# A change to a kernel

A Trainium2 kernel in raw Bass. Each change is traced through the code before it is run; then its result is given, and at the end why.

## The kernel

This version passes the check below. Parts that the changes do not touch are left out, as marked.

~~~python
from contextlib import ExitStack
import concourse.bass as bass
from concourse import mybir
P = 128
# ... lines 5 to 10 stand in the diff
RMAX = bass.bass_isa.ReduceOp.max
MAGIC = 12582912.0
BIG = 3.0e38
HEADS, TOP_K_RATIO = 4, 0.3
LN_EPS, RMS_EPS, Q_EPS = 1e-5, 1e-6, 1e-5
def build(nc, x, ctx_h, Wq, Wk, gamma_raw, w_gate, w_up, w_down, out):
    B, N, D = x.shape
    DM = ctx_h.shape[2]
    F = w_gate.shape[0]
    NT = N // P
    KD = D // P
    NU = F // 512
    KF = F // P
    TILES = B * NT
    GROUP = 2048
    K_TOP = max(1, int(N * TOP_K_RATIO))
    SIM_SCALE = 1.0 / (float(DM // HEADS) ** 0.5 * HEADS)
# ... lines 28 to 33 stand in the diff
        def sb(name, shape, dt=F32):
            return stack.enter_context(nc.sbuf_tensor(name, shape, dt))
        def ps(name, shape, dt=F32):
            return stack.enter_context(nc.psum_tensor(name, shape, dt))
        def sem(name):
            return stack.enter_context(nc.semaphore(name))
        X = sb("X", [P, B, NT, D])
        C = sb("C", [P, B, NT, DM])
        WgT = sb("WgT", [P, F // P, KD, P], BF16)
        WuT = sb("WuT", [P, F // P, KD, P], BF16)
        WdT = sb("WdT", [P, KF, D], BF16)
        identf = sb("identf", [P, P])
        onesf = sb("onesf", [P, P])
        wqk = sb("wqk", [P, 2, DM])
        M = sb("M", [P, DM])
        iota8 = sb("iota8", [P, 8])
        halfc = sb("halfc", [P, 8])
        gam = sb("gam", [P, 8])
        wsum = sb("wsum", [P, 3, 4])
        wm = sb("wm", [P, 3])
        ws = sb("ws", [P, 3])
        S0 = sb("S0", [P, 4 * GROUP])
        S1 = sb("S1", [P, 4 * GROUP])
        wq_b = sb("wq_b", [P, 2, GROUP], BF16)
# ... lines 58 to 74 stand in the diff
        mvx = sb("mvx", [P, NT, 2])
# ... lines 76 to 92 stand in the diff
        hsc = sb("hsc", [P, 8])
        qh = sb("qh", [P, 4])
        dh = sb("dh", [P, 4])
        G = [ps(f"G{k}", [P, 512]) for k in range(2)]
        U = [ps(f"U{k}", [P, 512]) for k in range(2)]
        DN = ps("DN", [P, 512])
# ... lines 99 to 104 stand in the diff
        s_xin = [sem(f"s_xin{k}") for k in range(B)]
        s_win = [[sem(f"s_win{w}_{g}") for g in range(4)] for w in range(3)]
        s_const = sem("s_const")
# ... lines 108 to 114 stand in the diff
        s_msb = sem("s_msb")
# ... lines 116 to 118 left out
        hT_ready = sem("hT_ready")
        gt_psum = sem("gt_psum")
        GT_ready = sem("GT_ready")
        sim_psum = sem("sim_psum")
        sim_ready = sem("sim_ready")
# ... lines 124 to 131 stand in the diff
        miss_ready = sem("miss_ready")
# ... lines 133 to 136 left out
        x1_ready = sem("x1_ready")
# ... lines 138 to 143 stand in the diff
        xqT_ready = [sem(f"xqT_ready{k}") for k in range(NT)]
        g_psum = sem("g_psum")
        u_psum = sem("u_psum")
        silu_done = sem("silu_done")
        mul_done = sem("mul_done")
        ssh_ready = sem("ssh_ready")
        amh_ready = sem("amh_ready")
        hcoef = sem("hcoef")
# ... lines 152 to 155 left out
        final_done = sem("final_done")
# ... lines 157 to 162 stand in the diff
            sp.dma_start(wqk[:, 0, :], Wq).then_inc(s_small, 16)
            sp.dma_start(wqk[:, 1, :], Wk).then_inc(s_small, 16)
            sp.dma_start(gam[:, 0:1], gamma_raw.to_broadcast([P, 1])).then_inc(s_small, 16)
            sp.dma_start(X[:, 0], x[0].rearrange("(t p) d -> p t d", p=P)).then_inc(s_xin[0], 16)
            for w, src in ((0, w_gate), (1, w_up)):
                for g in range(4):
                    sp.dma_start(STAGE[w][:, g * GROUP:(g + 1) * GROUP].rearrange("p (c d) -> p c d", d=D),
                                 src[g * 512:(g + 1) * 512, :].rearrange("(c p) d -> p c d", p=P)
                                 ).then_inc(s_win[w][g], 16)
            for k in range(1, B):
                sp.dma_start(X[:, k], x[k].rearrange("(t p) d -> p t d", p=P)).then_inc(s_xin[k], 16)
            n = 0
            for w, dst in ((0, WgT), (1, WuT), (2, None)):
                for g in range(4):
                    sp.wait_ge(s_wq, n + 1)
                    if n >= 1:
                        sp.wait_ge(s_wtg[(n - 1) % 2], 16 * ((n - 1) // 2 + 1))
                    if w < 2:
                        o = dst[:, 4 * g:4 * g + 4].rearrange("p c k m -> p (c k) m")
                    else:
                        o = WdT[:, :, g * P:(g + 1) * P]
                    sp.dma_start_transpose(o, wq_b[:, n % 2, :]).then_inc(s_wtg[n % 2], 16)
                    if w == 0:
                        sp.dma_start(S0[:, g * GROUP:(g + 1) * GROUP],
                                     w_down[g * P:(g + 1) * P, :]).then_inc(s_win[2][g], 16)
                    n += 1
            def xq(a):
                for j in range(NT):
                    sp.wait_ge(qx_ready, NT * a + j + 1)
                    if a:
                        sp.wait_ge(u_psum, NU * (NT * (a - 1) + j + 1))
                    sp.dma_start_transpose(xqT[:, j], qx[:, j, :]).then_inc(xqT_ready[j], 16)
            def store(i):
                sp.wait_ge(final_done, i + 1)
                b, t = divmod(i, NT)
                sp.dma_start(out[b, t * P:(t + 1) * P, :], X[:, b, t, :]).then_inc(s_out, 16)
            xq(0)
            for i in range(TILES):
                if i % NT == NT - 1 and i + 1 < TILES:
                    xq(i // NT + 1)
                sp.wait_ge(hq_ready, i + 1)
# ... lines 204 to 208 left out
            store(TILES - 2)
            store(TILES - 1)
            sp.wait_ge(s_out, 16 * TILES)
        @block.tensor
        def _(pe):
            def pre(a):
                if a:
                    pe.wait_ge(sim_ready, NT * a)
                for j in range(NT):
                    last = nc.tensor.transpose(AT[:, j * P:(j + 1) * P], C[:, a, j, :], identf[:, :])
# ... lines 219 to 253 stand in the diff
                u = NU * i + n
                if n == 0:
                    pe.wait_ge(xqT_ready[t], 16 * (b + 1))
                if u >= 2:
                    pe.wait_ge(silu_done, u - 1)
                for k in range(KD):
                    last = nc.tensor.matmul(G[u % 2][:, :], xqT[:, t, k, :], WgT[:, 4 * n:4 * n + 4, k, :],
                                            start=(k == 0), stop=(k == KD - 1))
                last.then_inc(g_psum, 1)
                if u >= 2:
                    pe.wait_ge(mul_done, u - 1)
# ... lines 265 to 267 left out
                last.then_inc(u_psum, 1)
            def down(i):
# ... lines 270 to 272 left out
                for k in range(KF):
                    last = nc.tensor.matmul(DN[:, :], hqT[:, i % 2, k, :], WdT[:, k, :],
                                            start=(k == 0), stop=(k == KF - 1))
                last.then_inc(down_psum, 1)
            pe.wait_ge(s_small, 48)
            pe.wait_ge(s_const, 5)
            nc.tensor.matmul(TR[:, 0:DM], wqk[:, 0, :], wqk[:, 1, :], start=True, stop=True).then_inc(s_m, 1)
            pe.wait_ge(s_ctx, 16)
# ... lines 281 to 307 stand in the diff
        def _(act):
# ... lines 309 to 364 stand in the diff
                act.wait_ge(g_psum, u + 1)
                if n == 0:
                    act.wait_ge(xcoef, b + 1)
                if u >= 2:
                    act.wait_ge(mul_done, u - 1)
                A(sg[:, u % 2, :], G[u % 2][:, :], ACT.Silu, scale=gsc[:, b % 2, t:t + 1]).then_inc(silu_done, 1)
            def squares(i, half):
                act.wait_ge(mul_done, NU * i + 2 * half + 2)
                if i >= 4 and half == 0:
                    act.wait_ge(hcoef, i - 3)
                A(junk_a[:, 2 * (i % 2) + half, :], h[:, i % 2, half * 1024:(half + 1) * 1024], ACT.Square,
                  accum_out=ssh[:, i % 4, half:half + 1]).then_inc(ssh_ready, 1)
            def scale_h(i):
                act.wait_ge(hcoef, i + 1)
                if i:
# ... lines 380 to 397 stand in the diff
            A(M[:, :], TR[:, 0:DM], ACT.Copy, scale=SIM_SCALE).then_inc(s_msb, 1)
            evac_hT(0)
            evac_GT(0)
# ... lines 401 to 423 stand in the diff
                        squares(i - 1, 1)
                    if n == 2:
# ... lines 426 to 433 stand in the diff
        def _(dve):
            V = nc.vector
            def sim_stats(a, js):
                for j in js:
                    dve.wait_ge(sim_ready, NT * a + j + 1)
                    V.bn_stats(bns[:, j, :], sim[:, j, :])
                dve.drain()
                for j in js:
                    last = V.bn_aggr(mvs[:, j, :], bns[:, j, :])
                last.then_inc(simstat, 1)
            def x_stats(a, js):
                if js[0] == 0:
                    dve.wait_ge(s_xin[a], 16)
                for j in js:
                    V.bn_stats(bnx[:, j, :], X[:, a, j, :])
                dve.drain()
# ... lines 450 to 472 stand in the diff
                V.tensor_reduce(miss[:, 0:1], idx, AX.X, ALU.max, apply_absolute_value=True)
                dve.drain()
                V.tensor_scalar(miss[:, 1:2], miss[:, 0:1], 4.0, None, ALU.is_gt).then_inc(miss_ready, 1)
            def threshold(a):
                V.tensor_scalar(idx, c_fin, -1.0, float(K_TOP - 1), ALU.mult, ALU.add)
                dve.drain()
                V.tensor_scalar(idx, idx, 0.0, 7.0, ALU.max, ALU.min)
# ... lines 480 to 486 left out
            def masked(a):
                for j in range(NT):
                    dve.wait_ge(sig_ready, NT * a + j + 1)
                    V.scalar_tensor_tensor(sig[:, j, :], sim[:, j, :], thr[:, j:j + 1], sig[:, j, :],
                                           ALU.is_ge, ALU.mult).then_inc(a_ready, 1)
            def x1(a):
# ... lines 493 to 534 stand in the diff
                lo, hi, mid, c, up, dl, dr = (brk[:, k:k + 1] for k in range(7))
                with dve.If(missed != 0):
                    for j in range(NT):
                        V.tensor_reduce(lo, sim[:, j, :], AX.X, ALU.min)
                        V.tensor_reduce(hi, sim[:, j, :], AX.X, ALU.max)
                        V.tensor_reduce(dl, sim[:, j, :], AX.X, ALU.max, apply_absolute_value=True)
# ... lines 541 to 545 left out
                        with dve.Fori(0, BISECTIONS):
                            V.tensor_scalar(dl, lo, 0.5, None, ALU.mult)
                            dve.drain()
                            V.scalar_tensor_tensor(mid, hi, 0.5, dl, ALU.mult, ALU.add)
                            dve.drain()
                            V.tensor_scalar(mask[:, :], sim[:, j, :], mid, None, ALU.is_ge, ALU.add, accum_out=c)
                            dve.drain()
                            V.tensor_scalar(up, c, float(K_TOP), None, ALU.is_ge)
                            V.tensor_scalar(dr, c, float(K_TOP), None, ALU.is_lt)
                            dve.drain()
# ... lines 556 to 562 stand in the diff
                dve.wait_ge(silu_done, u + 1)
# ... lines 564 to 577 stand in the diff
                dve.wait_ge(down_psum, i + 1)
                dve.wait_ge(hcoef, i + 1)
                V.scalar_tensor_tensor(X[:, b, t, :], DN[:, :], dh[:, i % 4:i % 4 + 1], X[:, b, t, :],
                                       ALU.mult, ALU.add).then_inc(final_done, 1)
            def w_scale(w):
                dve.wait_ge(s_wtot, w + 1)
                V.tensor_reduce(wm[:, w:w + 1], DN[:, 0:4], AX.X, ALU.add)
                dve.drain()
# ... lines 586 to 595 stand in the diff
                                    ALU.add, ALU.min)
                    dve.drain()
# ... lines 598 to 626 stand in the diff
        def _(pool):
            G_ = nc.gpsimd
            rsq, root, recip = halfc[:, 0:1], halfc[:, 1:2], halfc[:, 2:3]
            def bc(col, n):
                return col.to_broadcast([P, n])
            G_.memset(identf[:, :], 0.0)
# ... lines 633 to 644 left out
            def sigmoids(a, js):
                for j in js:
                    pool.wait_ge(sim_ready, NT * a + j + 1)
                    G_.tensor_scalar(sig[:, j, :], sig[:, j, :], gam[:, 2:3], gam[:, 2:3],
                                     ALU.mult, ALU.add).then_inc(sig_ready, 1)
            def first_threshold(a):
                pool.wait_ge(simstat, 2 * a + 2)
# ... lines 652 to 670 stand in the diff
                    G_.tensor_scalar(thr_t, nthr, -1.0, 0.0, ALU.mult, ALU.add).then_inc(thr_dve, 1)
            def ln_coef(a):
                pool.wait_ge(xstat, 2 * a + 2)
                G_.tensor_scalar(lnc[:, 3, :], mvx[:, :, 1], LN_EPS, 1.0, ALU.add, ALU.mult)
                pool.drain()
                G_.tensor_tensor(lnc[:, 0, :], lnc[:, 3, :], bc(rsq, NT), ALU.pow)
                pool.drain()
                G_.tensor_scalar(lnc[:, 3, :], lnc[:, 0, :], gam[:, 3:4], 0.0, ALU.mult, ALU.add)
                pool.drain()
# ... lines 680 to 689 stand in the diff
                for j in range(NT):
# ... lines 691 to 809 stand in the diff
# ... lines 810 to 828 left out
~~~

## The check

Each version is built for the chip and then run in the instruction-level simulator with its race detector on. The run must end, and the outputs must be finite and agree with the reference within bounds. A version can fail by a data race, a semaphore race, a deadlock, NaN or inf, wrong values, a read of memory that it has not written, or a refusal by the build. The simulator fills memory that was never written with NaN and refuses most reads of bytes that still belong to an earlier tile.

## Change 1, to the kernel above

~~~diff
--- before.py
+++ after.py
@@ -5,6 +5,7 @@
 F32 = mybir.dt.float32
 BF16 = mybir.dt.bfloat16
 I32 = mybir.dt.int32
+I8 = mybir.dt.int8
 ALU = mybir.AluOpType
 ACT = mybir.ActivationFunctionType
 AX = mybir.AxisListType
@@ -28,6 +29,7 @@
     AIM = K_TOP - 4.5
     START_Z = 0.525
     STEPS = (1 / 170, 1 / 250, 1 / 250, 1 / 500)
+    LEAD = 4
     BISECTIONS = 300
     assert NT == 4 and DM == P and NU == 4 and N == D == 512
     with ExitStack() as stack:
@@ -58,17 +60,19 @@
         S0b = S0[:, :].bitcast(BF16)
         hq = S0b[:, 0:2 * F].rearrange("p (a f) -> p a f", a=2)
         hqT = S0b[:, 2 * F:4 * F].rearrange("p (a k m) -> p a k m", a=2, k=KF)
-        sg = S0[:, 2 * F:2 * F + 1024].rearrange("p (a f) -> p a f", a=2)
-        junk_a = S0b[:, 4 * F + 2048:6 * F + 2048].rearrange("p (a f) -> p a f", a=4)
+        junk_w = WdT[:, :, :].rearrange("p k d -> p (k d)").rearrange("p (g f) -> p g f", g=4)
         h = S1[:, 0:2 * F].rearrange("p (a f) -> p a f", a=2)
         yh = S1[:, 2 * F:3 * F]
-        hT = sb("hT", [P, 2, N])
-        GT = sb("GT", [P, 2, N])
+        sg = S1[:, 3 * F:3 * F + 1024].rearrange("p (a f) -> p a f", a=2)
+        junk_a = S1[:, 3 * F + 1024:4 * F].bitcast(I8).rearrange("p (a f) -> p a f", a=4)
+        hT = sb("hT", [P, N])
+        GT = sb("GT", [P, N])
         sim = sb("sim", [P, NT, N])
+        xc = sb("xc", [P, NT, N])
         sig = sb("sig", [P, NT, N])
         mask = sb("mask", [P, N])
         below = sb("below", [P, N])
-        junk_s = sb("junk_s", [P, NT, N], BF16)
+        junk_s = sb("junk_s", [P, NT, N], I8)
         qx = sb("qx", [P, NT, D], BF16)
         xqT = sb("xqT", [P, NT, KD, P], BF16)
         bnx = sb("bnx", [P, NT, 6])
@@ -76,17 +80,18 @@
         bns = sb("bns", [P, NT, 6])
         mvs = sb("mvs", [P, NT, 2])
         lnc = sb("lnc", [P, 4, NT])
-        srch = sb("srch", [P, 12, NT])
-        sd, nthr, thr_t, sdg2, sdg3, cs, cnt, step_t, c_fin, idx, thr, ptmp = (srch[:, k, :] for k in range(12))
+        srch = sb("srch", [P, 8, NT])
+        sd, nthr, thr_t, cs, c_fin, idx, thr, ptmp = (srch[:, k, :] for k in range(8))
         m8 = sb("m8", [P, NT, 8])
         pick = sb("pick", [P, NT, 8])
         miss = sb("miss", [P, 2])
         flag = sb("flag", [P, 2])
         brk = sb("brk", [P, 8])
         xs = sb("xs", [P, 12, NT])
-        sumx, nmean, ssx, amx, rs, rr, inv_x, t0_x, t1_x, qsx, xs_u1, xs_u2 = (xs[:, k, :] for k in range(12))
+        sumx, nmean, ssx, amx, var_x, rr, m_x, dx, inv_x, qsx, su_x = (xs[:, k, :] for k in range(11))
         gsc = sb("gsc", [P, 2, NT])
         usc = sb("usc", [P, 2, NT])
+        su2 = sb("su2", [P, 2, NT])
         ssh = sb("ssh", [P, 4, 2])
         am4 = sb("am4", [P, 4, NU])
         amh = sb("amh", [P, 4])
@@ -99,6 +104,7 @@
         AT = ps("AT", [P, 512])
         SIM = ps("SIM", [P, 512])
         TR = ps("TR", [P, 512])
+        TRB = [TR, SIM]
         SB = [SIM, AT]
         s_small = sem("s_small")
         s_ctx = sem("s_ctx")
@@ -108,7 +114,9 @@
         s_wabs = sem("s_wabs")
         s_wtot = sem("s_wtot")
         s_wscale = sem("s_wscale")
-        s_wy = sem("s_wy")
+        s_wy_act = sem("s_wy_act")
+        s_wy_pool = sem("s_wy_pool")
+        dve_step = sem("dve_step")
         s_wq = sem("s_wq")
         s_wtg = [sem(f"s_wtg{k}") for k in range(2)]
         s_m = sem("s_m")
@@ -124,8 +132,6 @@
         sig_ready = sem("sig_ready")
         xstat = sem("xstat")
         simstat = sem("simstat")
-        lncoef = sem("lncoef")
-        lnx_ready = sem("lnx_ready")
         thr_act = sem("thr_act")
         thr_dve = sem("thr_dve")
         cnt_act = sem("cnt_act")
@@ -138,6 +144,8 @@
         xc_ready = sem("xc_ready")
         ssx_ready = sem("ssx_ready")
         amx_ready = sem("amx_ready")
+        rr_ready = sem("rr_ready")
+        qsx_ready = sem("qsx_ready")
         xcoef = sem("xcoef")
         yx_ready = sem("yx_ready")
         qx_ready = sem("qx_ready")
@@ -157,6 +165,11 @@
         s_out = sem("s_out")
         STAGE = [S0, S1, S0]
         block = stack.enter_context(nc.Block())
+        def attention_slot(attn, slot):
+            for a in range(1, B):
+                k = slot + LEAD - NU * NT * (a - 1)
+                if LEAD <= k < NU * NT + LEAD or (a > 1 and 0 <= k < LEAD):
+                    attn(a, k)
         @block.sync
         def _(sp):
             sp.dma_start(C[:, :, :, :], ctx_h.rearrange("b (t p) d -> p b t d", p=P)).then_inc(s_ctx, 16)
@@ -219,35 +232,36 @@
                 last.then_inc(ctxT_psum, 1)
             def pre_g(a):
                 pe.wait_ge(hT_ready, a + 1)
-                nc.tensor.matmul(AT[:, :], M[:, :], hT[:, a % 2, :], start=True, stop=True).then_inc(gt_psum, 1)
+                nc.tensor.matmul(AT[:, :], M[:, :], hT[:, :], start=True, stop=True).then_inc(gt_psum, 1)
             def sims(a, js):
                 for j in js:
                     if j == js[0]:
                         pe.wait_ge(GT_ready, a + 1)
                     if j >= 2:
                         pe.wait_ge(sim_ready, NT * a + j - 1)
-                    elif a:
-                        pe.wait_ge(sim_ready, NT * a)
-                    nc.tensor.matmul(SB[j % 2][:, :], GT[:, a % 2, j * P:(j + 1) * P], hT[:, a % 2, :],
+                    elif a and j == 0:
+                        pe.wait_ge(x1_ready, NT * a)
+                    nc.tensor.matmul(SB[j % 2][:, :], GT[:, j * P:(j + 1) * P], hT[:, :],
                                      start=True, stop=True).then_inc(sim_psum, 1)
             def a_transposes(a):
                 pe.wait_ge(a_ready, NT * a + NT)
                 for j in range(NT):
-                    if NT * a + j:
-                        pe.wait_ge(x1_ready, NT * a + j)
+                    if NT * a + j >= 2:
+                        pe.wait_ge(x1_ready, NT * a + j - 1)
                     for s in range(NT):
-                        last = nc.tensor.transpose(TR[:, s * P:(s + 1) * P], sig[:, s, j * P:(j + 1) * P], identf[:, :])
+                        last = nc.tensor.transpose(TRB[j % 2][:, s * P:(s + 1) * P], sig[:, s, j * P:(j + 1) * P],
+                                                   identf[:, :])
                     last.then_inc(aT_psum, 1)
-            def attn(a, s):
-                if s == 0:
+            def attn(a, k):
+                if k == 0:
                     sims(a, (0, 1))
-                if s == 1:
+                elif k == 1:
                     sims(a, (2, 3))
-                if s == 8 and a + 1 < B:
+                elif k == 8 and a + 1 < B:
                     pre(a + 1)
-                if s == 9 and a + 1 < B:
+                elif k == 10 and a + 1 < B:
                     pre_g(a + 1)
-                if s == 14:
+                elif k == 15:
                     a_transposes(a)
             def gate_up(i, n):
                 b, t = divmod(i, NT)
@@ -281,27 +295,32 @@
             pre(0)
             pe.wait_ge(s_msb, 1)
             pre_g(0)
-            sims(0, (0, 1))
-            sims(0, (2, 3))
-            for w in range(3):
-                if w == 2:
-                    for s in range(2, 14):
-                        attn(0, s)
+            attn(0, 0)
+            attn(0, 1)
+            def w_total(w):
                 pe.wait_ge(s_wabs, 4 * (w + 1))
                 if w:
                     pe.wait_ge(s_wscale, w)
                 nc.tensor.matmul(DN[:, 0:4], onesf[:, :], wsum[:, w, :], start=True, stop=True).then_inc(s_wtot, 1)
-            attn(0, 14)
-            pe.wait_ge(s_wtg[0], 16 * 6)
-            pe.wait_ge(s_wtg[1], 16 * 6)
+            w_total(0)
+            w_total(1)
+            attn(0, 8)
+            attn(0, 10)
+            attn(0, 15)
+            attn(1, 0)
+            attn(1, 1)
+            w_total(2)
+            pe.wait_ge(s_wtg[0], 16 * 4)
+            pe.wait_ge(s_wtg[1], 16 * 4)
             for i in range(TILES):
-                b, t = divmod(i, NT)
                 for n in range(NU):
                     gate_up(i, n)
                     if n == 1 and i >= 2:
+                        if i == 2:
+                            pe.wait_ge(s_wtg[0], 16 * 6)
+                            pe.wait_ge(s_wtg[1], 16 * 6)
                         down(i - 2)
-                    if b + 1 < B:
-                        attn(b + 1, NU * t + n)
+                    attention_slot(attn, NU * i + n)
             down(TILES - 2)
             down(TILES - 1)
         @block.scalar
@@ -309,56 +328,38 @@
             A = nc.scalar.activation
             def evac_hT(a):
                 act.wait_ge(ctxT_psum, a + 1)
-                A(hT[:, a % 2, :], AT[:, :], ACT.Copy).then_inc(hT_ready, 1)
+                A(hT[:, :], AT[:, :], ACT.Copy).then_inc(hT_ready, 1)
             def evac_GT(a):
                 act.wait_ge(gt_psum, a + 1)
-                A(GT[:, a % 2, :], AT[:, :], ACT.Copy).then_inc(GT_ready, 1)
+                A(GT[:, :], AT[:, :], ACT.Copy).then_inc(GT_ready, 1)
             def sims(a, js):
                 for j in js:
                     act.wait_ge(sim_psum, NT * a + j + 1)
-                    if a:
-                        act.wait_ge(qx_ready, NT * (a - 1) + j + 1)
+                    if a and j == 0:
                         act.wait_ge(aT_psum, NT * a)
                         act.wait_ge(w_ready, NT * a)
                     A(sim[:, j, :], SB[j % 2][:, :], ACT.Copy)
                     A(sig[:, j, :], SB[j % 2][:, :], ACT.Tanh, scale=0.5).then_inc(sim_ready, 1)
-            def counts(a, r, js):
-                for j in js:
-                    if j == js[0]:
-                        act.wait_ge(thr_act, 2 * a + r + 1)
+            def counts(a, r):
+                act.wait_ge(thr_act, 4 * a + r + 1)
+                for j in range(NT):
                     A(junk_s[:, j, :], sim[:, j, :], ACT.Sign, bias=nthr[:, j:j + 1],
                       accum_out=cs[:, j:j + 1]).then_inc(cnt_act, 1)
-            def lnx(a, js):
-                act.wait_ge(lncoef, a + 1)
-                for j in js:
-                    A(X[:, a, j, :], X[:, a, j, :], ACT.Identity, bias=lnc[:, 2, j:j + 1],
-                      scale=lnc[:, 1, j:j + 1]).then_inc(lnx_ready, 1)
             def x_squares(a):
                 for j in range(NT):
                     act.wait_ge(xc_ready, NT * a + j + 1)
-                    A(junk_s[:, j, :], sim[:, j, :], ACT.Square, accum_out=ssx[:, j:j + 1]).then_inc(ssx_ready, 1)
-            def x_scale(a):
-                act.wait_ge(xcoef, a + 1)
-                act.wait_ge(amx_ready, NT * a + NT)
-                for j in range(NT):
-                    A(sim[:, j, :], sim[:, j, :], ACT.Identity, bias=halfc[:, 3:4],
-                      scale=qsx[:, j:j + 1]).then_inc(yx_ready, 1)
-            def attn(a, s):
-                if s < 2:
-                    sims(a, (2 * s, 2 * s + 1))
-                elif s in (3, 4):
-                    counts(a, 0, (2 * (s - 3), 2 * (s - 3) + 1))
-                elif s in (5, 6):
-                    counts(a, 1, (2 * (s - 5), 2 * (s - 5) + 1))
-                elif s in (7, 8):
-                    lnx(a, (2 * (s - 7), 2 * (s - 7) + 1))
-                elif s == 9 and a + 1 < B:
+                    A(junk_s[:, j, :], xc[:, j, :], ACT.Square, accum_out=ssx[:, j:j + 1]).then_inc(ssx_ready, 1)
+            def attn(a, k):
+                if k < 2:
+                    sims(a, (2 * k, 2 * k + 1))
+                elif k in (3, 5, 7, 9):
+                    counts(a, (k - 3) // 2)
+                elif k == 10 and a + 1 < B:
                     evac_hT(a + 1)
-                elif s == 10 and a + 1 < B:
+                elif k == 12 and a + 1 < B:
                     evac_GT(a + 1)
-                elif s == 15:
+                elif k == 16:
                     x_squares(a)
-                    x_scale(a)
             def silu(i, n):
                 b, t = divmod(i, NT)
                 u = NU * i + n
@@ -380,18 +381,16 @@
                     act.wait_ge(hq_ready, i)
                 A(yh, h[:, i % 2, :], ACT.Identity, bias=halfc[:, 3:4],
                   scale=qh[:, i % 4:i % 4 + 1]).then_inc(yh_ready, 1)
-            def w_abs(w):
-                for g in range(4):
+            def w_abs(w, groups):
+                for g in groups:
                     act.wait_ge(s_win[w][g], 16)
-                    A(wabs_out(g), STAGE[w][:, g * GROUP:(g + 1) * GROUP], ACT.Abs,
+                    A(junk_w[:, g, :], STAGE[w][:, g * GROUP:(g + 1) * GROUP], ACT.Abs,
                       accum_out=wsum[:, w, g:g + 1]).then_inc(s_wabs, 1)
-            def wabs_out(g):
-                return WdT[:, 4 * g:4 * g + 4, :].rearrange("p k d -> p (k d)")
-            def w_scale(w):
+            def w_scale(w, groups):
                 act.wait_ge(s_wscale, w + 1)
-                for g in range(4):
+                for g in groups:
                     seg = STAGE[w][:, g * GROUP:(g + 1) * GROUP]
-                    A(seg, seg, ACT.Identity, bias=halfc[:, 3:4], scale=ws[:, w:w + 1]).then_inc(s_wy, 1)
+                    A(seg, seg, ACT.Identity, bias=halfc[:, 3:4], scale=ws[:, w:w + 1]).then_inc(s_wy_act, 1)
             act.wait_ge(s_small, 48)
             A(gam[:, 1:2], gam[:, 0:1], ACT.Tanh, scale=0.5).then_inc(s_gam, 1)
             act.wait_ge(s_m, 1)
@@ -401,23 +400,24 @@
             attn(0, 0)
             attn(0, 1)
             act.wait_ge(s_const, 5)
-            w_abs(0)
-            w_scale(0)
             attn(0, 3)
-            attn(0, 4)
-            w_abs(1)
+            w_scale(0, (0,))
             attn(0, 5)
-            attn(0, 6)
-            w_scale(1)
+            w_scale(0, (1,))
             attn(0, 7)
-            attn(0, 8)
+            w_abs(1, (0, 1))
             attn(0, 9)
+            w_abs(1, (2, 3))
+            w_scale(1, (0, 1))
             attn(0, 10)
-            w_abs(2)
-            w_scale(2)
-            attn(0, 15)
+            attn(0, 12)
+            w_abs(2, (0, 1))
+            attn(0, 16)
+            w_abs(2, (2, 3))
+            attn(1, 0)
+            attn(1, 1)
+            attn(1, 3)
             for i in range(TILES):
-                b, t = divmod(i, NT)
                 for n in range(NU):
                     silu(i, n)
                     if n == 0 and i:
@@ -426,8 +426,7 @@
                         squares(i, 0)
                         if i:
                             scale_h(i - 1)
-                    if b + 1 < B:
-                        attn(b + 1, NU * t + n)
+                    attention_slot(attn, NU * i + n)
             squares(TILES - 1, 1)
             scale_h(TILES - 1)
         @block.vector
@@ -450,23 +449,27 @@
                 for j in js:
                     last = V.bn_aggr(mvx[:, j, :], bnx[:, j, :])
                 last.then_inc(xstat, 1)
-            def counts(a, r, js):
-                for j in js:
-                    V.tensor_scalar(mask[:, :], sim[:, j, :], thr_t[:, j:j + 1], None, ALU.is_ge, ALU.add,
-                                    accum_out=cnt[:, j:j + 1])
-                    dve.drain()
-            def update(r):
-                V.scalar_tensor_tensor(step_t, cnt, AIM, (sdg2, sdg3)[r - 2], ALU.subtract, ALU.mult)
-                dve.drain()
-                V.tensor_tensor(thr_t, thr_t, step_t, ALU.add)
-                dve.drain()
-            def rank8(j, t_col):
-                V.tensor_scalar(mask[:, :], sim[:, j, :], t_col, None, ALU.is_ge, ALU.add,
-                                accum_out=c_fin[:, j:j + 1])
-                dve.drain()
-                V.scalar_tensor_tensor(below[:, :], mask[:, :], -BIG, sim[:, j, :], ALU.mult, ALU.add)
-                dve.drain()
-                V.max(m8[:, j, :], below[:, :])
+            chain = [0]
+            def mark(ins):
+                ins.then_inc(dve_step, 1)
+                chain[0] += 1
+                return chain[0]
+            def rank_count(j, t_col):
+                return mark(V.tensor_scalar(mask[:, :], sim[:, j, :], t_col, None, ALU.is_ge, ALU.add,
+                                            accum_out=c_fin[:, j:j + 1]))
+            def rank_below(j):
+                return mark(V.scalar_tensor_tensor(below[:, :], mask[:, :], -BIG, sim[:, j, :], ALU.mult, ALU.add))
+            def rank_max(j):
+                return mark(V.max(m8[:, j, :], below[:, :]))
+            def rank(a, j, between):
+                if j == 0:
+                    dve.wait_ge(thr_dve, a + 1)
+                n = rank_count(j, thr_t[:, j:j + 1])
+                between()
+                dve.wait_ge(dve_step, n)
+                n = rank_below(j)
+                dve.wait_ge(dve_step, n)
+                rank_max(j)
             def note_misses(a):
                 V.tensor_scalar(idx, c_fin, AIM, None, ALU.subtract)
                 dve.drain()
@@ -493,42 +496,49 @@
                 for j in range(NT):
                     dve.wait_ge(w_ready, NT * a + j + 1)
                     dve.wait_ge(aT_psum, NT * a + j + 1)
-                    V.scalar_tensor_tensor(X[:, a, j, :], TR[:, :], 1.0, X[:, a, j, :], ALU.mult, ALU.add,
+                    V.scalar_tensor_tensor(X[:, a, j, :], TRB[j % 2][:, :], 1.0, X[:, a, j, :], ALU.mult, ALU.add,
                                            accum_out=sumx[:, j:j + 1]).then_inc(x1_ready, 1)
             def x_absmax(a):
                 for j in range(NT):
                     dve.wait_ge(xc_ready, NT * a + j + 1)
-                    V.tensor_reduce(amx[:, j:j + 1], sim[:, j, :], AX.X, ALU.max,
-                                    apply_absolute_value=True).then_inc(amx_ready, 1)
-            def attn(a, s):
-                if s in (1, 2):
-                    sim_stats(a, (2 * s - 2, 2 * s - 1))
-                elif s in (3, 4):
-                    x_stats(a, (2 * s - 6, 2 * s - 5))
-                elif s in (7, 8):
-                    if s == 7:
-                        dve.wait_ge(thr_dve, a + 1)
-                    counts(a, 2, (2 * s - 14, 2 * s - 13))
-                    if s == 8:
-                        update(2)
-                elif s in (9, 10):
-                    counts(a, 3, (2 * s - 18, 2 * s - 17))
-                    if s == 10:
-                        update(3)
-                elif s in (11, 12):
-                    for j in (2 * s - 22, 2 * s - 21):
-                        rank8(j, thr_t[:, j:j + 1])
-                    if s == 12:
+                    V.tensor_reduce(amx[:, j:j + 1], xc[:, j, :], AX.X, ALU.max, apply_absolute_value=True)
+                dve.drain()
+            def x_coef(a):
+                dve.wait_ge(rr_ready, a + 1)
+                V.tensor_tensor(m_x, rr, amx, ALU.mult)
+                dve.drain()
+                V.tensor_scalar(dx, m_x, Q_EPS, 1.0 / 127.0, ALU.max, ALU.mult)
+                dve.drain()
+                V.reciprocal(inv_x, dx)
+                dve.drain()
+                V.tensor_tensor(qsx, rr, inv_x, ALU.mult).then_inc(qsx_ready, 1)
+                V.tensor_scalar(gsc[:, a % 2, :], dx, wm[:, 0:1], None, ALU.mult)
+                V.tensor_scalar(usc[:, a % 2, :], dx, wm[:, 1:2], None, ALU.mult)
+                dve.drain()
+                V.scalar_tensor_tensor(su2[:, a % 2, :], usc[:, a % 2, :], 1.0 / F, usc[:, a % 2, :],
+                                       ALU.mult, ALU.mult).then_inc(xcoef, 1)
+            def attn(a, k, between=None):
+                if k == 1:
+                    sim_stats(a, (0, 1))
+                elif k == 2:
+                    sim_stats(a, (2, 3))
+                elif k in (4, 6):
+                    x_stats(a, (k - 4, k - 3))
+                elif k in (10, 11, 12, 13):
+                    rank(a, k - 10, between or (lambda: None))
+                    if k == 13:
                         dve.drain()
                         note_misses(a)
-                elif s == 13:
+                elif k == 14:
                     general_path(a)
                     threshold(a)
                     masked(a)
-                elif s == 14:
+                elif k == 15:
                     x1(a)
-                elif s == 15:
+                elif k == 16:
                     x_absmax(a)
+                elif k == 17:
+                    x_coef(a)
             def general_path(a):
                 dve.wait_ge(flag_ready, a + 1)
                 missed = dve.value_load(flag[0:1, 0:1].bitcast(I32))
@@ -556,7 +566,12 @@
                             V.copy_predicated(lo, up.bitcast(I32), mid)
                             V.copy_predicated(hi, dr.bitcast(I32), mid)
                             dve.drain()
-                        rank8(j, hi)
+                        V.tensor_scalar(mask[:, :], sim[:, j, :], hi, None, ALU.is_ge, ALU.add,
+                                        accum_out=c_fin[:, j:j + 1])
+                        dve.drain()
+                        V.scalar_tensor_tensor(below[:, :], mask[:, :], -BIG, sim[:, j, :], ALU.mult, ALU.add)
+                        dve.drain()
+                        V.max(m8[:, j, :], below[:, :])
                         dve.drain()
             def mul(i, n):
                 u = NU * i + n
@@ -564,14 +579,14 @@
                 dve.wait_ge(u_psum, u + 1)
                 if n == 0 and i >= 2:
                     dve.wait_ge(yh_ready, i - 1)
-                seg = h[:, i % 2, n * 512:(n + 1) * 512]
-                V.tensor_tensor(seg, U[u % 2][:, :], sg[:, u % 2, :], ALU.mult).then_inc(mul_done, 1)
-                dve.drain()
-                V.tensor_reduce(am4[:, i % 4, n:n + 1], seg, AX.X, ALU.max, apply_absolute_value=True)
+                V.tensor_tensor(h[:, i % 2, n * 512:(n + 1) * 512], U[u % 2][:, :], sg[:, u % 2, :],
+                                ALU.mult).then_inc(mul_done, 1)
+            def h_absmax(i, n):
+                dve.wait_ge(mul_done, NU * i + n + 1)
+                V.tensor_reduce(am4[:, i % 4, n:n + 1], h[:, i % 2, n * 512:(n + 1) * 512], AX.X, ALU.max,
+                                apply_absolute_value=True)
                 if n == NU - 1:
                     dve.drain()
-                    if i >= 4:
-                        dve.wait_ge(hcoef, i - 3)
                     V.tensor_reduce(amh[:, i % 4:i % 4 + 1], am4[:, i % 4, :], AX.X, ALU.max).then_inc(amh_ready, 1)
             def final(i):
                 b, t = divmod(i, NT)
@@ -586,10 +601,18 @@
                 V.tensor_scalar(wm[:, w:w + 1], wm[:, w:w + 1], 1.0 / (F * D), Q_EPS, ALU.mult, ALU.max)
                 dve.drain()
                 V.reciprocal(ws[:, w:w + 1], wm[:, w:w + 1]).then_inc(s_wscale, 1)
-            def w_quant(w):
-                for g in range(4):
+            def w_abs(w, groups):
+                for g in groups:
+                    dve.wait_ge(s_win[w][g], 16)
+                    V.tensor_reduce(wsum[:, w, g:g + 1], STAGE[w][:, g * GROUP:(g + 1) * GROUP], AX.X, ALU.add,
+                                    apply_absolute_value=True).then_inc(s_wabs, 1)
+            def w_quant(w, groups):
+                for g in groups:
                     n = 4 * w + g
-                    dve.wait_ge(s_wy, n + 1)
+                    if w < 2 and g < 2:
+                        dve.wait_ge(s_wy_act, 2 * w + g + 1)
+                    else:
+                        dve.wait_ge(s_wy_pool, (2 * w + g - 1) if w < 2 else (4 + g + 1))
                     if n >= 2:
                         dve.wait_ge(s_wtg[n % 2], 16 * (n // 2))
                     V.tensor_scalar(wq_b[:, n % 2, :], STAGE[w][:, g * GROUP:(g + 1) * GROUP], -MAGIC, 1.0,
@@ -598,29 +621,37 @@
                     V.tensor_scalar(wq_b[:, n % 2, :], wq_b[:, n % 2, :], -1.0, None, ALU.max).then_inc(s_wq, 1)
             attn(0, 1)
             attn(0, 2)
-            attn(0, 3)
             attn(0, 4)
+            attn(0, 6)
+            w_abs(0, range(4))
             w_scale(0)
-            w_quant(0)
+            w_quant(0, range(4))
+            for k in range(10, 14):
+                attn(0, k)
+            attn(0, 14)
             w_scale(1)
-            attn(0, 7)
-            attn(0, 8)
-            w_quant(1)
-            for s in range(9, 13):
-                attn(0, s)
+            w_quant(1, (0, 1))
+            attn(0, 15)
+            w_quant(1, (2, 3))
+            attn(0, 16)
+            attn(0, 17)
+            attn(1, 1)
+            attn(1, 2)
             w_scale(2)
-            attn(0, 13)
-            attn(0, 14)
-            w_quant(2)
-            attn(0, 15)
             for i in range(TILES):
-                b, t = divmod(i, NT)
                 for n in range(NU):
+                    u = NU * i + n
                     mul(i, n)
+                    before = (lambda: h_absmax((u - 1) // NU, (u - 1) % NU)) if u else (lambda: None)
+                    ranked = any(10 <= u + LEAD - NU * NT * (a - 1) < 14 for a in range(1, B))
+                    if not ranked:
+                        before()
                     if n == 2 and i >= 2:
                         final(i - 2)
-                    if b + 1 < B:
-                        attn(b + 1, NU * t + n)
+                    attention_slot(lambda a, k: attn(a, k, before), u)
+                    if u < 4:
+                        w_quant(2, (u,))
+            h_absmax(TILES - 1, NU - 1)
             final(TILES - 2)
             final(TILES - 1)
         @block.gpsimd
@@ -652,19 +683,17 @@
                 G_.tensor_tensor(sd, mvs[:, :, 1], bc(root, NT), ALU.pow)
                 pool.drain()
                 G_.tensor_scalar(ptmp, sd, -START_Z, 0.0, ALU.mult, ALU.add)
-                G_.tensor_scalar(sdg2, sd, STEPS[2], 0.0, ALU.mult, ALU.add)
-                G_.tensor_scalar(sdg3, sd, STEPS[3], 0.0, ALU.mult, ALU.add)
                 pool.drain()
                 G_.tensor_tensor(nthr, ptmp, mvs[:, :, 0], ALU.subtract).then_inc(thr_act, 1)
             def update(a, r):
-                pool.wait_ge(cnt_act, NT * (2 * a + r) + NT)
+                pool.wait_ge(cnt_act, NT * (4 * a + r) + NT)
                 g = STEPS[r] / 2
                 G_.tensor_scalar(ptmp, cs, N - 2 * AIM, g, ALU.add, ALU.mult)
                 pool.drain()
                 G_.tensor_tensor(ptmp, ptmp, sd, ALU.mult)
                 pool.drain()
                 last = G_.tensor_tensor(nthr, nthr, ptmp, ALU.subtract)
-                if r == 0:
+                if r < 3:
                     last.then_inc(thr_act, 1)
                 else:
                     pool.drain()
@@ -680,10 +709,15 @@
                 G_.tensor_scalar(lnc[:, 1, :], lnc[:, 3, :], 1.0, 1.0, ALU.mult, ALU.add)
                 G_.tensor_tensor(lnc[:, 2, :], lnc[:, 3, :], mvx[:, :, 0], ALU.mult)
                 pool.drain()
-                G_.tensor_scalar(lnc[:, 2, :], lnc[:, 2, :], -1.0, 0.0, ALU.mult, ALU.add).then_inc(lncoef, 1)
+                G_.tensor_scalar(lnc[:, 2, :], lnc[:, 2, :], -1.0, 0.0, ALU.mult, ALU.add)
+                pool.drain()
+            def lnx(a, js):
+                for j in js:
+                    G_.tensor_scalar(X[:, a, j, :], X[:, a, j, :], lnc[:, 1, j:j + 1], lnc[:, 2, j:j + 1],
+                                     ALU.mult, ALU.add)
             def add_a(a):
-                for j in range(NT):
-                    pool.wait_ge(lnx_ready, NT * a + j + 1)
+                pool.drain()
+                for j in range(NT):
                     pool.wait_ge(a_ready, NT * a + j + 1)
                     G_.tensor_tensor(X[:, a, j, :], X[:, a, j, :], sig[:, j, :], ALU.add).then_inc(w_ready, 1)
             def centre(a):
@@ -691,119 +725,111 @@
                     pool.wait_ge(x1_ready, NT * a + j + 1)
                     G_.tensor_scalar(nmean[:, j:j + 1], sumx[:, j:j + 1], -1.0 / D, 0.0, ALU.mult, ALU.add)
                     pool.drain()
-                    G_.tensor_scalar(sim[:, j, :], X[:, a, j, :], nmean[:, j:j + 1], 1.0,
+                    G_.tensor_scalar(xc[:, j, :], X[:, a, j, :], nmean[:, j:j + 1], 1.0,
                                      ALU.add, ALU.mult).then_inc(xc_ready, 1)
-            def x_coef(a):
+            def x_rr(a):
                 pool.wait_ge(ssx_ready, NT * a + NT)
-                pool.wait_ge(amx_ready, NT * a + NT)
-                G_.tensor_scalar(t0_x, ssx, 1.0 / D, 0.0, ALU.mult, ALU.add)
-                pool.drain()
-                G_.tensor_scalar(t1_x, t0_x, LN_EPS, 1.0, ALU.add, ALU.mult)
-                pool.drain()
-                G_.tensor_tensor(rs, t1_x, bc(rsq, NT), ALU.pow)
-                pool.drain()
-                G_.tensor_tensor(xs_u1, rs, rs, ALU.mult)
-                pool.drain()
-                G_.tensor_tensor(xs_u1, xs_u1, t0_x, ALU.mult)
-                pool.drain()
-                G_.tensor_scalar(xs_u1, xs_u1, RMS_EPS, 1.0, ALU.add, ALU.mult)
-                pool.drain()
-                G_.tensor_tensor(xs_u2, xs_u1, bc(rsq, NT), ALU.pow)
-                pool.drain()
-                G_.tensor_tensor(rr, rs, xs_u2, ALU.mult)
-                pool.drain()
-                G_.tensor_tensor(t1_x, rr, amx, ALU.mult)
-                pool.drain()
-                G_.tensor_scalar(t1_x, t1_x, Q_EPS, None, ALU.max)
-                pool.drain()
-                G_.tensor_tensor(inv_x, t1_x, bc(recip, NT), ALU.pow)
-                G_.tensor_scalar(xs_u1, t1_x, 1.0 / 127.0, 0.0, ALU.mult, ALU.add)
-                pool.drain()
-                G_.tensor_tensor(xs_u2, rr, inv_x, ALU.mult)
-                if a >= 2:
-                    pool.wait_ge(hcoef, NT * (a - 1))
-                    pool.wait_ge(silu_done, NU * NT * (a - 1))
-                G_.tensor_scalar(gsc[:, a % 2, :], xs_u1, wm[:, 0:1], 0.0, ALU.mult, ALU.add)
-                G_.tensor_scalar(usc[:, a % 2, :], xs_u1, wm[:, 1:2], 0.0, ALU.mult, ALU.add)
-                pool.drain()
-                G_.tensor_scalar(qsx, xs_u2, 127.0, 0.0, ALU.mult, ALU.add).then_inc(xcoef, 1)
+                G_.tensor_scalar(var_x, ssx, (1.0 + RMS_EPS) / D, LN_EPS * RMS_EPS, ALU.mult, ALU.add)
+                pool.drain()
+                G_.tensor_tensor(rr, var_x, bc(rsq, NT), ALU.pow).then_inc(rr_ready, 1)
             def x_round(a):
-                for j in range(NT):
-                    pool.wait_ge(yx_ready, NT * a + j + 1)
+                pool.wait_ge(qsx_ready, a + 1)
+                for j in range(NT):
+                    G_.tensor_scalar(xc[:, j, :], xc[:, j, :], qsx[:, j:j + 1], MAGIC, ALU.mult, ALU.add)
+                    pool.drain()
                     if a:
                         pool.wait_ge(xqT_ready[j], 16 * a)
-                    G_.tensor_scalar(qx[:, j, :], sim[:, j, :], -MAGIC, 1.0, ALU.add, ALU.mult).then_inc(qx_ready, 1)
+                    G_.tensor_scalar(qx[:, j, :], xc[:, j, :], -MAGIC, 1.0, ALU.add, ALU.mult).then_inc(qx_ready, 1)
             def any_miss(a):
                 pool.wait_ge(miss_ready, a + 1)
                 G_.partition_all_reduce(flag[:, 0:1], miss[:, 1:2], P, RMAX).then_inc(flag_ready, 1)
-            def attn(a, s):
-                if s == 1:
+            def attn(a, k):
+                if k == 1:
                     sigmoids(a, (0, 1))
-                elif s == 2:
+                elif k == 2:
                     sigmoids(a, (2, 3))
                     first_threshold(a)
-                elif s == 4:
-                    update(a, 0)
-                elif s == 5:
+                elif k in (3, 5, 7, 9):
+                    update(a, (k - 3) // 2)
+                elif k == 8:
                     ln_coef(a)
-                elif s == 6:
-                    update(a, 1)
-                elif s == 12:
+                elif k in (10, 12):
+                    lnx(a, (k - 10, k - 9))
+                elif k == 13:
                     any_miss(a)
-                elif s == 13:
+                elif k == 14:
                     add_a(a)
-                elif s == 14:
+                elif k == 15:
                     centre(a)
-                elif s == 15:
-                    x_coef(a)
+                elif k == 16:
+                    x_rr(a)
+                elif k == 18:
                     x_round(a)
             def h_coef(i):
                 b, t = divmod(i, NT)
                 c = i % 4
-                su = usc[:, b % 2, t:t + 1]
-                k = [hsc[:, n:n + 1] for n in range(8)]
+                su, su2f = usc[:, b % 2, t:t + 1], su2[:, b % 2, t:t + 1]
+                v0, v1, r, sr, m, inv = (hsc[:, n:n + 1] for n in range(6))
+                if t == 0:
+                    pool.wait_ge(xcoef, b + 1)
                 pool.wait_ge(ssh_ready, 2 * i + 2)
+                G_.tensor_scalar(v0, ssh[:, c, 0:1], su2f, RMS_EPS, ALU.mult, ALU.add)
+                pool.drain()
+                G_.tensor_scalar(v1, ssh[:, c, 1:2], su2f, v0, ALU.mult, ALU.add)
+                pool.drain()
+                G_.tensor_tensor(r, v1, rsq, ALU.pow)
+                pool.drain()
+                G_.tensor_tensor(sr, r, su, ALU.mult)
+                pool.drain()
                 pool.wait_ge(amh_ready, i + 1)
-                G_.tensor_tensor(k[0], ssh[:, c, 0:1], ssh[:, c, 1:2], ALU.add)
-                pool.drain()
-                G_.tensor_scalar(k[1], k[0], su, su, ALU.mult, ALU.mult)
-                G_.tensor_tensor(k[5], amh[:, c:c + 1], su, ALU.mult)
-                pool.drain()
-                G_.tensor_scalar(k[2], k[1], 1.0 / F, RMS_EPS, ALU.mult, ALU.add)
-                pool.drain()
-                G_.tensor_tensor(k[3], k[2], rsq, ALU.pow)
-                pool.drain()
-                G_.tensor_tensor(k[6], k[5], k[3], ALU.mult)
-                G_.tensor_tensor(k[4], k[3], su, ALU.mult)
-                pool.drain()
-                G_.tensor_scalar(k[6], k[6], Q_EPS, None, ALU.max)
-                pool.drain()
-                G_.tensor_tensor(k[7], k[6], recip, ALU.pow)
+                G_.tensor_scalar(m, amh[:, c:c + 1], sr, Q_EPS, ALU.mult, ALU.max)
+                pool.drain()
+                G_.tensor_tensor(inv, m, recip, ALU.pow)
                 if i >= 4:
                     pool.wait_ge(final_done, i - 3)
-                G_.tensor_scalar(dh[:, c:c + 1], k[6], 1.0 / 127.0, wm[:, 2:3], ALU.mult, ALU.mult)
-                pool.drain()
-                G_.tensor_scalar(qh[:, c:c + 1], k[7], k[4], 127.0, ALU.mult, ALU.mult).then_inc(hcoef, 1)
+                G_.tensor_scalar(dh[:, c:c + 1], m, 1.0 / 127.0, wm[:, 2:3], ALU.mult, ALU.mult)
+                pool.drain()
+                G_.tensor_scalar(qh[:, c:c + 1], inv, sr, 127.0, ALU.mult, ALU.mult).then_inc(hcoef, 1)
             def h_round(i):
                 pool.wait_ge(yh_ready, i + 1)
                 if i >= 2:
                     pool.wait_ge(hqT_ready[i % 2], 16 * (i // 2))
                 G_.tensor_scalar(hq[:, i % 2, :], yh, -MAGIC, 1.0, ALU.add, ALU.mult).then_inc(hq_ready, 1)
-            for s in range(13):
-                attn(0, s)
+            def w_scale(w, groups):
+                pool.wait_ge(s_wscale, w + 1)
+                for g in groups:
+                    seg = STAGE[w][:, g * GROUP:(g + 1) * GROUP]
+                    G_.tensor_scalar(seg, seg, ws[:, w:w + 1], MAGIC, ALU.mult, ALU.add).then_inc(s_wy_pool, 1)
+            attn(0, 1)
+            attn(0, 2)
+            attn(0, 3)
+            w_scale(0, (2,))
+            attn(0, 5)
+            w_scale(0, (3,))
+            attn(0, 7)
+            attn(0, 8)
+            attn(0, 9)
+            attn(0, 10)
+            attn(0, 12)
+            w_scale(1, (2, 3))
             attn(0, 13)
             attn(0, 14)
-            pool.wait_ge(s_wscale, 3)
             attn(0, 15)
+            attn(0, 16)
+            attn(0, 18)
+            attn(1, 1)
+            attn(1, 2)
+            attn(1, 3)
+            w_scale(2, range(4))
             for i in range(TILES):
-                b, t = divmod(i, NT)
                 for n in range(NU):
                     if n == 1 and i:
                         h_coef(i - 1)
-                    if n == 2 and i:
+                    if n == 3 and i:
+                        if i == 1:
+                            pool.wait_ge(s_wq, 12)
                         h_round(i - 1)
-                    if b + 1 < B:
-                        attn(b + 1, NU * t + n)
+                    attention_slot(attn, NU * i + n)
             h_coef(TILES - 1)
             h_round(TILES - 1)
 _INS = ["x", "ctx_512", "L0_xattn_Wq", "L0_xattn_Wk", "L0_xattn_gamma_raw", "L0_ffn_w_gate", "L0_ffn_w_up",
~~~

### Trace

1. Hunks in order.
   - Constants: `I8` and `LEAD = 4` are added.
   - Buffers: `sg` and `junk_a` move into S1 group 3. `junk_w` is laid over `WdT`. `hT` and `GT` become single-buffered. `xc` is new, `junk_s` is I8, and `srch` shrinks. `su2` and `TRB = [TR, SIM]` are added.
   - Semaphores: `s_wy` is split into `s_wy_act` and `s_wy_pool`. `dve_step`, `rr_ready` and `qsx_ready` are added. `lncoef` and `lnx_ready` are removed.
   - Schedule: `attention_slot` is added.
   - PE: slots are renumbered, `a_transposes` alternates banks, and `w_total` is interleaved.
   - ACT: four count rounds, weight work split by group, and no lnx or x_scale.
   - DVE: `rank` is chained by `dve_step`, with `x_coef`, `w_abs(0)`, a delayed `h_absmax`, and `w_quant(2)` in the main loop.
   - Pool: `lnx`, `x_rr`, `x_round`, a new `h_coef`, a share of `w_scale`, and a new prologue order.

2. Space. With F = 2048 and D = 512, S0 + S1 are 65536 bytes and the three weight tensors 49152. The identity, ones, wqk and M take 2560, and wq_b 8192. hT + GT take 4096, sim + xc + sig 24576, mask + below 4096, junk_s 2048, and qx + xqT 8192. That sums to 168448, plus about 1.4 KB of small tensors and 10240 per batch. B is not printed. At B = 4 the total is about 210.8 KB (bytes/1000), against about 208 KiB (about 212.8 KB) usable by the Trainium skill's SBUF page. The net growth is near 2 KB, so no refusal follows. PSUM holds G×2, U×2, DN, AT, SIM and TR, which is 8 banks.

3. `junk_a`: S1 columns 7168..8191 are 1024 words, or 4096 int8, viewed as 4 × 1024. The Square output is 1024 wide, so the shape matches. Does `sg` overwrite w_up group 3 while it is still needed? The first `silu` waits `g_psum` 1, and PE first waits `s_wtg[0]` and `s_wtg[1]` at 64. Those are reached by transposes n = 0..7, after `s_wq` 8. Those waits order it.

4. S0 as hq/hqT against w_down: `w_quant(2, (u,))` still reads S0 in tile 0. Pool does `pool.wait_ge(s_wq, 12)` before the first `h_round`, and the hqT DMA follows `hq_ready`. `junk_w` writes precede `s_wabs` 12, then `s_wtot`, `s_wscale`, scaling, quantising and the WdT transposes.

5. `s_wabs` now has two incrementing engines. Could ACT's `w_abs(1, (0, 1))` satisfy PE's wait for 4? ACT has earlier run `w_scale(0, (0,))`, which waits `s_wscale` 1, and that follows PE's `w_total(0)`. Likewise `w_abs(2, ...)` follows `s_wscale` 2. Both values keep one meaning.

6. `s_wy_act`: values 1, 2 for w = 0 and 3, 4 for w = 1. `s_wy_pool`: 1, 2, then 3, 4, then 5..8. The expression `(2 * w + g - 1)` gives 1, 2, 3, 4, and `4 + g + 1` gives 5..8. The numbers agree with the order issued.

7. Prologue on DVE by hand. `attn(0, 1)`, `(0, 2)`, `(0, 4)` and `(0, 6)` need sims and X only. `w_abs(0, range(4))` makes `s_wabs` 4. PE's `w_total(0)` gives `s_wtot` 1, and `w_scale(0)` makes `s_wscale` 1. `w_quant(0, range(4))` needs ACT groups 0, 1 and Pool groups 2, 3.

8. Can those be delivered? Pool: `attn(0, 3)` needs `cnt_act` 4 and gives `thr_act` 2, then `w_scale(0, (2,))` passes on `s_wscale` 1. `attn(0, 5)` needs `cnt_act` 8, which ACT's `attn(0, 5)` gives after `w_scale(0, (0,))`. Then comes `w_scale(0, (3,))`. ACT's `w_scale(0, (1,))` has no further need. `w_quant(0)` completes with SP's transposes.

9. Next on DVE: ranks k = 10..13 wait `thr_dve` 1. Pool reaches it in `attn(0, 9)`, after `cnt_act` 16 from ACT's `attn(0, 9)`. Between ACT's 7 and 9 stands `w_abs(1, (0, 1))`, which waits on DMA loads only. Pool's `attn(0, 8)` waits `xstat` 2, already given. So DVE finishes the ranks and `note_misses(0)`, and `miss_ready` becomes 1.

10. DVE then issues `attn(0, 14)`, whose first call is `general_path(0)` with `dve.wait_ge(flag_ready, a + 1)`, that is `flag_ready` ≥ 1. Only after it does the prologue reach `w_scale(1)`. Who gives `flag_ready`? It is `any_miss`: `G_.partition_all_reduce(...).then_inc(flag_ready, 1)`, which runs in Pool's `attn(0, 13)`.

11. Pool's printed order is `attn(0, 10)`, `attn(0, 12)`, `w_scale(1, (2, 3))`, `attn(0, 13)`. Its `w_scale` begins with `pool.wait_ge(s_wscale, w + 1)`, here ≥ 2. The increment printed for `s_wscale` is DVE's `V.reciprocal(ws[:, w:w + 1], ...).then_inc(s_wscale, 1)`. At this point only `w_scale(0)` has run, so the value is 1. The second increment is DVE's `w_scale(1)`, behind `attn(0, 14)`.

12. Can another increment break this? PE's `w_total(1)` can run: `s_wabs` 8 arrives from ACT, `s_wscale` 1 holds, and `s_wtot` becomes 2. That feeds DVE's `w_scale(1)` but does not replace it. ACT stops too, in `w_scale(1, (0, 1))`, waiting `s_wscale` 2. No printed line of PE, ACT or SP increments `s_wscale` or `flag_ready`. DVE waits for Pool's `flag_ready`, and Pool waits for DVE's `s_wscale`. Each increment lies behind the other engine's wait in that engine's own stream, with straight-line code before the `If`.

13. Remaining places, briefly. `hT` single-buffered: `evac_hT(1)` waits `ctxT_psum` 2, issued by PE after sims of a = 0, and the skill says matmuls complete in program order. SIM reuse: `sims(1, ...)` waits `x1_ready` 4. `rank`: `dve_step` has one incrementing engine, and each wait demands the full running count, so mask and accumulator are complete before they are read. `x_coef`: `dx` = m/127 and `qsx` = rr/dx match the removed `xs_u2 * 127`. `var_x` expands to var + RMS·var + LN·RMS, equal to the old two-step product. Nothing here fails earlier than the prologue.

14. Weighing. The circular wait of steps 10 and 11 is met in the prologue, on every schedule and for any data, before any tile is computed. No race or bad value was found ahead of it. The forecast is a deadlock between DVE at `flag_ready` ≥ 1 and Pool at `s_wscale` ≥ 2, with ACT held behind.

Verdict before the run: it deadlocks (chance of passing: 3 in 100).

### Result

The version deadlocked.

~~~text
DeadlockException: Deadlock detected!
simulate(): machine quiescent with 58 timeline(s) still parked — deadlock:
  core 0 I-1388: parked on SemWait { wait: SyncWait { sync_type: semaphore, id: 121, ant_name: Some("s_wscale"), wait_mode: sem_ge_imm, wait_value: Some(2), wait_reg: None }, receive_overhead_ns: 8 }
  core 0 I-1961: parked on SemWait { wait: SyncWait { sync_type: semaphore, id: 145, ant_name: Some("flag_ready"), wait_mode: sem_ge_imm, wait_value: Some(1), wait_reg: None }, receive_overhead_ns: 11 }
[cut]
~~~

## Trying a fix

Steps 10 and 11: I-1388 is parked on s_wscale 2 and I-1961 on flag_ready 1; the message is cut. attn(0, 13) must precede Pool's w_scale. The same slip: SP's ninth transpose wants s_wq 9, behind mul(0, 0), which needs xqT_ready from the later xq(0).

~~~diff
--- before.py
+++ after.py
@@ -186,6 +186,14 @@
                 sp.dma_start(X[:, k], x[k].rearrange("(t p) d -> p t d", p=P)).then_inc(s_xin[k], 16)
             n = 0
+            def xq(a):
+                for j in range(NT):
+                    sp.wait_ge(qx_ready, NT * a + j + 1)
+                    if a:
+                        sp.wait_ge(u_psum, NU * (NT * (a - 1) + j + 1))
+                    sp.dma_start_transpose(xqT[:, j], qx[:, j, :]).then_inc(xqT_ready[j], 16)
             for w, dst in ((0, WgT), (1, WuT), (2, None)):
                 for g in range(4):
+                    if n == 8:
+                        xq(0)
                     sp.wait_ge(s_wq, n + 1)
                     if n >= 1:
@@ -200,15 +208,8 @@
                                      w_down[g * P:(g + 1) * P, :]).then_inc(s_win[2][g], 16)
                     n += 1
-            def xq(a):
-                for j in range(NT):
-                    sp.wait_ge(qx_ready, NT * a + j + 1)
-                    if a:
-                        sp.wait_ge(u_psum, NU * (NT * (a - 1) + j + 1))
-                    sp.dma_start_transpose(xqT[:, j], qx[:, j, :]).then_inc(xqT_ready[j], 16)
             def store(i):
                 sp.wait_ge(final_done, i + 1)
                 b, t = divmod(i, NT)
                 sp.dma_start(out[b, t * P:(t + 1) * P, :], X[:, b, t, :]).then_inc(s_out, 16)
-            xq(0)
             for i in range(TILES):
                 if i % NT == NT - 1 and i + 1 < TILES:
@@ -812,6 +813,6 @@
             attn(0, 10)
             attn(0, 12)
+            attn(0, 13)
             w_scale(1, (2, 3))
-            attn(0, 13)
             attn(0, 14)
             attn(0, 15)
~~~

Pool can now give flag_ready 1 once miss_ready is 1, so DVE reaches w_scale(1). SP issues xq(0) after eight weight transposes; qx_ready 4 needs only DVE's prologue work, so PE can start tile 0 and mul(0, 0) frees s_wq 9. All transposes stay on SP's stream, and no count or buffer changes. The remaining risk is a race or a value error in the large change, which the early deadlock hid; lines left out add some doubt. Chance of passing: 80 in 100.

The patched version passed the check.

The passing run confirms that the two moves together end the deadlock; neither was run alone, nor the patched version on a chip. The patch cures the fault. DVE's order in the change already needed both moves: `s_wscale` 2 comes behind its wait for `flag_ready` 1, and `s_wq` 9 behind `mul(0, 0)`, which needs the first transpose of `xq(0)`. The forecast's "needs only DVE's prologue work" is false: `qx_ready` also needs Pool's `x_round` and ACT's `ssx_ready`.

## Why change 1 failed

The deciding rule comes from the code: no increment may sit behind the wait it must release, across in-order streams. Before the change DVE issued `w_scale(1)` ahead of `attn(0, 7)`, and Pool's prologue waited on `s_wscale` only after `attn(0, 14)`.

The second cycle, not run alone, breaks the same rule through SP's queue. Its order was safe while DVE ran all of `w_quant(2)` before its first `mul`; moving that work into the main loop put `s_wq` 9 behind tile 0, which needs `xq(0)`.

A chip would hang as well, since no engine can send the missing increment.

The trace in hindsight. The forecast was right, and by the real cause. Steps 10 and 11 decided it, and step 12 held in showing that no other line raises either semaphore. The space total, the `s_wy_act` and `s_wy_pool` values and the count-round values recount correctly. The trace missed the SP cycle between the w = 2 transposes and `xq(0)`; step 4 touched those transposes without asking what stands behind them in SP's stream. The run of the patched version shows that steps 3 to 6 and 13 hid no fault that the check sees, since the buffers, counts and arithmetic they cover are unchanged there.

To carry over. When a change interleaves prologue work across engines or moves it into the main loop, list each engine's waits and increments in issue order, including the DMA queue's unchanged order, and look for a chain of waits, through two engines or more, in which each awaited increment lies behind the next wait and the last lies behind the first. After finding one cycle, assume it released and trace on.
